# A change to a kernel

A Trainium2 kernel in raw Bass. Each change is traced through the code before it is run; then its result is given, and at the end why.

## The inputs

From the reference program:

~~~python
kernel_name = 'mk_decoder_postln_d1_seqx_r8_faa8b7'
~~~

The reference program's inputs, by name, type and shape:

~~~text
x: float32 [8, 256, 128]
ctx_1024: float32 [8, 256, 128]
L0_attn_ln_w: float32 [128]
L0_attn_ln_b: float32 [128]
L0_attn_W_in: float32 [128, 580]
L0_attn_dt_bias: float32 [4]
L0_attn_A_log: float32 [4]
L0_attn_D: float32 [4]
L0_attn_rms_w: float32 [256]
L0_attn_W_out: float32 [256, 128]
L0_xattn_Wq: float32 [128, 128]
L0_xattn_bq: float32 [128]
L0_xattn_Wk: float32 [128, 128]
L0_xattn_bk: float32 [128]
L0_xattn_Wv: float32 [128, 128]
L0_xattn_bv: float32 [128]
L0_xattn_Wo: float32 [128, 128]
L0_xattn_bo: float32 [128]
L0_ffn_gate_kernel: float32 [128, 8]
L0_ffn_w0: float32 [8, 128, 512]
L0_ffn_w1: float32 [8, 128, 512]
L0_ffn_wo: float32 [8, 512, 128]
~~~

## The kernel

This version passes the check below. Parts that the changes do not touch are left out, as marked.

~~~python
from contextlib import ExitStack
import itertools
import numpy as np
import concourse.bass as bass
from concourse import mybir
F32 = mybir.dt.float32
F32R = mybir.dt.float32r
I32 = mybir.dt.int32
U32 = mybir.dt.uint32
BF16 = mybir.dt.bfloat16
ACT = mybir.ActivationFunctionType
ALU = mybir.AluOpType
AX_X = mybir.AxisListType.X
P = 128
B = 8
S = 256
D = 128
NT = B * S // P
TPS = S // P
# ... lines 20 to 26 left out
AH = 16
HD = D // AH
GJ = 4
GR = AH // GJ
RING = 4
NP = 4
PAIRS_B = AH // 2
NPAIR = PAIRS_B * B
LEAD = 13
NE = 8
FF = 512
FC = FF // P
BANK = 512
TOPK = 2
T = B * S
# ... lines 42 to 48 stand in the diff
TILE_GROUPS = [slice(t, u) for t, u in zip([0, *FULL_TILES], [*FULL_TILES, SLOT_TILES])]
ROW, ROW_CODE, ROW_WEIGHT = D + 2, D, D + 1
EXPERT_ROWS = T + P
SLOT_ROWS = P + NE * EXPERT_ROWS
# ... lines 53 to 60 stand in the diff
GROUP = 4
TURNED_SUMS = 2
END_TILES, END_BY_ACT = (0, 2, 6, 10, 14, 16), 12
END_LAST = len(END_TILES) - 2
# ... lines 65 to 70 stand in the diff
SPLIT_LAG, ROWS_LAG = 0, 3
UNREAD_IN_MIX = {1: S, 4: S, 5: P, 8: 3 * P, 9: S, 13: 3 * P, 16: 3 * P, 17: 3 * P, 21: S, 24: 3 * P}
COLUMN_HALVES = (slice(0, P // 2), slice(P // 2, P))
def columns(*widths):
    ends = list(itertools.accumulate(widths))
# ... lines 76 to 85 left out
    def wait_ge(self, sem, value):
        if self.reached.get(id(sem), 0) < value:
            self.engine.wait_ge(sem, value)
            self.reached[id(sem)] = value
class Own:
    def __init__(self, queue, sem):
        self.queue, self.sem, self.n = queue, sem, 0
    def step(self, instruction):
        instruction.then_inc(self.sem, 1)
        self.n += 1
    def settle(self):
        self.queue.wait_ge(self.sem, self.n)
class Bank:
    def __init__(self, queue):
        self.queue, self.sem, self.value = queue, None, 0
    def freed_at(self, sem, value):
        self.sem, self.value = sem, value
    def wait(self):
        if self.sem is not None:
            self.queue.wait_ge(self.sem, self.value)
# ... lines 106 to 108 left out
    for stage, lag in LAGS:
# ... lines 110 to 114 left out
    for stage, lag in TILE_LAGS:
# ... lines 116 to 119 left out
    for (stage, lag), sooner in zip(AFTER, SOONER):
# ... lines 121 to 128 left out
AFTER = (
# ... lines 130 to 135 left out
    (whole("turn_heads"), 5),
    (half("divide", 1), 3),
    (half("divide", 0), 2),
    (half("evacuate", 1), 0),
)
# ... lines 141 to 149 stand in the diff
    5: (("divide", B - 1, 0),),
# ... lines 151 to 167 stand in the diff
def front_order():
    yield "norm_inputs", 0
    for i in range(NT + 1):
# ... lines 171 to 181 left out
        if g == 2:
            yield "unread", 1
    yield "unread", 3
# ... lines 185 to 215 stand in the diff
        exps = n if 0 <= n < NPAIR else None
        maxima = n + LEAD if 0 <= n + LEAD < NPAIR else None
        if exps is not None or maxima is not None:
            yield "scores", exps, maxima
        if exps is not None:
# ... lines 221 to 223 left out
        for stage, lag in (("split_maxima", SPLIT_LAG), ("maxima_out", ROWS_LAG)):
            b, late = divmod(n + LEAD + 1 - lag, PAIRS_B)
            if not late and 1 <= b <= B:
                yield stage, b - 1
        yield from (stage for stage in after_attention(n) if stage[0] in READY)
        weighed = quad - 1
        if 0 <= weighed < NPAIR // 2:
            yield "weigh", weighed, odd
            if odd and weighed % GR == GR // 2 - 1:
# ... lines 233 to 250 stand in the diff
    for h, half_tile in enumerate(expert_halves()):
        yield from END_HALVES.get(h, ())
        if 0 <= h - CLEAR_FROM < NE:
            yield "clear_rows", h - CLEAR_FROM
        yield from half_tile
HALF_SET, ZO_SET, E_SET, ZEROS_SET, VALS_ONES, ROUTE_CONSTS, W_OUT_SET = 1, 3, 4, 5, 6, 10, 12
ONE_SET, SP_IN, DT_READY, A_READY, AV_ZERO = 1, 2, 3, 4, 5
SP_EXP, SP_LN, NEG_A_EXP, CS_SET, DEC_SET = 1, 2, 3, 4, 7
SUMS_MM, CS_T = 1, 2
USED, SELECTED, ADDRESSED = 6, 7, 8
RANKED, ADDRESSES = 5, 6
SIGNALS = (
    "consts_g steps_pe steps_v steps_a own_v "
# ... lines 264 to 270 stand in the diff
).split()
ARRIVALS = (
    "rows0 rows1 rows2 rows3 ctx_g0 ctx_g1 w_first w_kv w_rest init_dram cs_out cs0 cs1 cs2 cs3 kw0 kw1 kr0 kr1 kr2 kr3 qw0 qw1 "
# ... lines 274 to 276 left out
def build(nc, A, out):
    ctx = ExitStack()
    with ctx:
# ... lines 280 to 282 left out
        def bank(n, k=1):
            return psum[:, n, :] if k == 1 else psum[:, n:n + k, :].rearrange("p k n -> p (k n)")
        s = {name: ctx.enter_context(nc.semaphore(f"s_{name}")) for name in SIGNALS}
        a = {name: ctx.enter_context(nc.semaphore(f"a_{name}")) for name in ARRIVALS}
        TE, V, C, G = nc.tensor, nc.vector, nc.scalar, nc.gpsimd
        EXPS, MAXIMA, AV, MISC, Y_SUMS, MIX = bank(0, 2), bank(2, 2), bank(4), bank(5), bank(6), bank(7)
        first, kv, rest = sb("first", [P, N_FIRST]), sb("kv", [P, N_KV]), sb("rest", [P, N_REST])
        ident, w_in, dt_bias = first[:, IDENT], first[:, W_IN], first[:, DT_BIAS]
        wk, wv, bv = kv[:, W_K], kv[:, W_V], kv[:, B_V]
        causal, after, before = rest[:, CAUSAL], rest[:, BELOW], rest[:, ABOVE]
        wq, wo, bo, d_skip, rms_w, gate = (rest[:, c] for c in (W_Q, W_O, B_O, D_SKIP, RMS_W, GATE))
        of_expert, spare_rows, iota = (rest[:, c] for c in (MASK, SPARE, IOTA))
# ... lines 295 to 326 left out
        count = sb("count", [P, NE])
# ... lines 328 to 332 left out
        gap_e = sb("gap_e", [P, TPS])
        place_u = sb("place_u", [P, 2, TOPK * TPS], U32)
        of_row = sb("of_row", [P, NE])
        rows_of = sb("rows_of", [P, 1])
        used_s = sb("used_s", [P, 1])
        used_b = sb("used_b", [P, 1], BF16)
        in_full = sb("in_full", [P, 1])
# ... lines 340 to 386 left out
        w_tile = sb("w_tile", [P, WS, UP_ALL * FF])
        xg = sb("xg", [P, XG, ROW])
        xT = sb("xT", [P, XT, D])
# ... lines 390 to 405 left out
        oT = r2_oT[:, S:2 * S]
# ... lines 407 to 409 left out
        sil = work[:, 0:2 * FF].rearrange("p (n c) -> p n c", n=2)
# ... lines 411 to 414 left out
        def probs(n):
# ... lines 416 to 430 left out
        def sums_turned(t):
            return (AV, MISC)[t]
        def second_slot(n):
            return n - LEAD > LAST_MIXER and (n - LEAD - LAST_MIXER) % 2 == 1
# ... lines 435 to 449 stand in the diff
            y, turned = bank(6 + i % 2)[:, 0:D], bank(6 + i % 2)[:, D:2 * D]
            return y, turned
        def end_rows(g):
            return a["ctx_g0" if g == END_LAST else f"rows{g}"]
        def all_scattered(q):
            for r in range(Y_RING):
                q.wait_ge(a[f"y_out{r}"], 16 * len(range(r, SLOT_TILES, Y_RING)))
        def sync_program():
# ... lines 458 to 469 left out
            for i, dram in enumerate((q_dram, k_dram)):
                SY.dma_start(dram.rearrange("b p c q -> p c b q")[:, 3],
                             zo[:, i, :].unsqueeze(1).to_broadcast([P, B, S])).then_inc(a["init_dram"], 16)
            q.wait_ge(s["consts_g"], ZEROS_SET)
            SY.dma_start(slots_dram[0:P, :], zeros[:, :]).then_inc(a["init_dram"], 16)
            def keys_values(b):
                slot = b % 2
                head, rest = (split_k[:, slot, i, :].bitcast(F32) for i in range(2))
                q.wait_ge(s["key_hi"], b + 1)
                SY.dma_start(k_dram[b, :, 0:3:2, :], head.unsqueeze(1).to_broadcast([P, 2, S])).then_inc(a[f"kw{slot}"], 16)
                q.wait_ge(s["key_lo"], b + 1)
                SY.dma_start(k_dram[b, :, 1, :], rest).then_inc(a[f"kw{slot}"], 16)
            def query(b):
                slot = b % 2
# ... lines 484 to 509 left out
            def sums():
# ... lines 511 to 519 left out
            def clear_rows(e):
# ... lines 521 to 528 left out
            def load_tile(i):
                q.wait_ge(s["steps_v"], tile_ready(i))
# ... lines 531 to 538 left out
            def load_weights(n):
# ... lines 540 to 542 left out
            def load_down(e):
# ... lines 544 to 546 left out
            stages = dict(keys_values=keys_values, query=query, load_keys=load_keys, load_queries=load_queries,
                          maxima_out=maxima_out, load_weights=load_weights, load_down=load_down, sums=sums, load_sums=load_sums,
                          clear_rows=clear_rows, load_tile=load_tile)
# ... lines 550 to 561 left out
        def tensor_program():
            q = Queue(nc.tensor)
            misc, mix_bank = Bank(q), Bank(q)
            misc.freed_at(s["fall"], TURNED_SUMS)
            def turn_normed(t):
                slot = t % 2
# ... lines 568 to 571 left out
            def project(t):
                slot = t % 2
# ... lines 574 to 586 left out
            def keys_values(b):
                slot = b % 2
# ... lines 589 to 609 left out
            def sums():
# ... lines 611 to 699 left out
            def turn_x1(b):
                q.wait_ge(s["x1"], TPS * b + 2)
                mix_bank.wait()
# ... lines 703 to 706 left out
            def query(b):
                mix_bank.wait()
                q.wait_ge(s["x1T"], b + 1)
                TE.matmul(MIX[:, S:2 * S], wq[:, :], x1T[:, :], start=True, stop=True).then_inc(s["q_mm"], 1)
                mix_bank.freed_at(s["split_lo"], b + 1)
            def maximum(n, k, i):
                b, pr = divmod(n, PAIRS_B)
                ring, (r, half) = b % RING, divmod(pr, 2)
                j = 2 * half + i
                rows_j = slice(32 * j, 32 * j + 32)
                return TE.matmul(maxima_of(n)[:, i * BANK + k * S:i * BANK + (k + 1) * S],
                                 queries[rows_j, ring, r, k * P:(k + 1) * P], keys[rows_j, ring, r, :],
                                 start=True, stop=True, tile_position=(32 * j, 0))
            def exponent(n, k, i):
                b, pr = divmod(n, PAIRS_B)
                ring, (r, half) = b % RING, divmod(pr, 2)
                j = 2 * half + i
                rows_j = slice(32 * j, 32 * j + 32)
                return TE.matmul(EXPS[:, i * BANK + k * S:i * BANK + (k + 1) * S],
                                 keys[rows_j, ring, r, k * P:(k + 1) * P], queries[rows_j, ring, r, :],
                                 start=True, stop=True, tile_position=(32 * j, 0))
            def scores(n, later):
                if later is not None:
                    b = later // PAIRS_B
# ... lines 731 to 737 stand in the diff
                    q.wait_ge(s["score"], GROUP)
                if n is not None:
                    b = n // PAIRS_B
                    q.wait_ge(a[f"mr{b % RING}"], MAX_ROWS * (b // RING + 1))
# ... lines 742 to 758 stand in the diff
                for k in range(TPS):
                    m = TE.transpose(MISC[0:2 * AH, k * P:(k + 1) * P],
                                     nm_parts[:, k].rearrange("p j i r -> p (j i r)").bitcast(F32), ident)
                m.then_inc(s["nm_t"], 1)
                misc.freed_at(s["nm_out"], b + 1)
            def weigh(quad, k):
                b, r = divmod(quad, GR)
                if k == 0:
                    q.wait_ge(s["probs"], 2 * quad + 2)
                    q.wait_ge(s["steps_v"], AV_ZERO)
                    q.wait_ge(s["av_lo"], (quad // 2 + 1) // 2)
                    q.wait_ge(s["av_hi"], quad // 2 // 2)
# ... lines 771 to 774 left out
                if k == 1:
                    m.then_inc(s["av_mm"], 1)
            def divide(b, half):
                q.wait_ge(s["av_lo"], b + 1)
                q.wait_ge(s["av_hi"], b + 1)
                misc.wait()
                for g in range(4):
                    m = TE.transpose(MISC[:, g * P:(g + 1) * P], avT[:, g * S + half * P:g * S + (half + 1) * P], ident)
                m.then_inc(s["heads_t"], 1)
                misc.freed_at(s["o_norm"], TPS * b + half + 1)
            def turn_heads(b):
                q.wait_ge(s["o_norm"], TPS * b + 2)
                misc.wait()
# ... lines 788 to 801 left out
            def split_x2(b):
                misc.wait()
# ... lines 804 to 810 left out
            def gate_top(b):
                misc.wait()
# ... lines 813 to 819 left out
            def rank_chosen(b):
                q.wait_ge(s["chosen"], b + 1)
                q.wait_ge(s["consts_g"], ROUTE_CONSTS)
                misc.wait()
                for t in range(TPS):
                    for u in range(t):
                        TE.matmul(MISC[:, t * NE:(t + 1) * NE], ones_b[:, :], chosen[:, u, :], start=u == 0, stop=False)
                    TE.matmul(MISC[:, t * NE:(t + 1) * NE], before_b[:, :], chosen[:, t, :], start=t == 0, stop=True)
                for t in range(TPS):
                    m = TE.matmul(MISC[:, TPS * NE:(TPS + 1) * NE], ones_b[:, :], chosen[:, t, :],
                                  start=t == 0, stop=t == TPS - 1)
                m.then_inc(s["rank_mm"], 1)
                misc.freed_at(s["counted"], b + 1)
# ... lines 833 to 882 stand in the diff
                                  start=c == 0, stop=c == FC - 1)
                m.then_inc(s["down_mm"], 1)
            front = dict(turn_normed=turn_normed, project=project,
                         turn_bc=turn_bc, sums=sums, score_tiles=score_tiles, unread=unread)
            for stage, *at in front_order():
                if stage in front:
                    front[stage](*at)
            middle = dict(turn_context=turn_context, keys_values=keys_values, unread_step=unread_step, unread_in_mix=unread_in_mix, mix_matrix=mix_matrix, mix=mix, turn_mixed=turn_mixed, mix_project=mix_project,
# ... lines 891 to 897 stand in the diff
        def vector_program():
            q = Queue(nc.vector)
            own = Own(q, s["own_v"])
            def norm_inputs(g):
# ... lines 902 to 911 left out
                for t in tt:
                    V.tensor_scalar(xn[:, t, :], x_in[:, t, :], mv[:, t, 0:1], rstd[:, t:t + 1],
                                    ALU.subtract, ALU.mult).then_inc(s["xn"], 1)
            def project(t):
# ... lines 916 to 918 left out
                V.tensor_tensor(dts[:, t, :], pb[:, DZ:DIN], dt_bias[:, :], ALU.add).then_inc(s["dts"], 1)
            def keys_values(b):
                slot = b % 2
                q.wait_ge(s["key_hi"], b + 1)
                V.scalar_tensor_tensor(split_k[:, slot, 1, :], bank(1)[:, 0:S], kv[:, B_K],
                                       split_k[:, slot, 0, :].bitcast(F32), ALU.add, ALU.subtract).then_inc(s["key_lo"], 1)
# ... lines 925 to 944 left out
                V.scalar_tensor_tensor(sp_d[:, :], dts_flat, -1.0, dts_flat, ALU.mult, ALU.min).then_inc(s["steps_v"], 1)
# ... lines 946 to 960 left out
                V.scalar_tensor_tensor(dts_flat, dts_flat, 0.0, sp_l[:, :], ALU.max, ALU.add).then_inc(s["steps_v"], 1)
# ... lines 962 to 978 left out
            def mix(t):
                b, k = divmod(t, TPS)
                bb, ring = b % 2, t % 4
                add = skip[:, ring].rearrange("p h c -> p (h c)")
                q.wait_ge(s["y_mm"], t + 1)
                if k == 1:
# ... lines 985 to 993 left out
                    add = yoff[:, :]
# ... lines 995 to 997 left out
                V.tensor_tensor(y[:, bb, k, :], Y_SUMS[:, 0:DI], add, ALU.add).then_inc(s["y_sum"], 1)
            def mix_residual(b):
# ... lines 1000 to 1003 left out
                for k in range(TPS):
                    V.scalar_tensor_tensor(r1[:, bb, k, :], MIX[:, k * D:(k + 1) * D], rms[:, bb, k:k + 1],
                                           x_in[:, TPS * b + k, :], ALU.mult, ALU.add).then_inc(s["r1"], 1)
# ... lines 1007 to 1012 left out
            def mix_norm(b):
                bb = b % 2
                q.wait_ge(s["ln1"], b + 1)
                for k in range(TPS):
                    V.tensor_scalar(x1[:, TPS * b + k, :], r1[:, bb, k, :], mv1[:, bb, k, 0:1], rs1[:, bb, k:k + 1],
                                    ALU.subtract, ALU.mult).then_inc(s["x1"], 1)
            def query(b):
                slot = b % 2
                q.wait_ge(s["split_hi"], b + 1)
                V.scalar_tensor_tensor(split_qk[:, slot, 1, :], MIX[:, S:2 * S], kv[:, B_Q],
                                       split_qk[:, slot, 0, :].bitcast(F32), ALU.add, ALU.subtract).then_inc(s["split_lo"], 1)
            def maxima(n):
                b, pr = divmod(n, PAIRS_B)
                r, half = divmod(pr, 2)
# ... lines 1027 to 1034 stand in the diff
                    q.wait_ge(s["heads_t"], TPS * b)
                    q.wait_ge(a["init_dram"], INIT)
                    V.tensor_copy(avT[:, BANK:], AV).then_inc(s["av_hi"], 1)
            def divide(b, half):
                av = MISC.rearrange("p (r j c) -> p r j c", r=GR, c=32)
                q.wait_ge(s["heads_t"], TPS * b + half + 1)
                q.wait_ge(s["o_norm"], TPS * b + half)
                own.step(V.reciprocal(rec[:, :].rearrange("p (r j) -> p r j", r=GR), av[:, :, :, HD]))
                own.settle()
                q.wait_ge(s["o_t"], b)
                V.tensor_tensor(o_sb[:, half, :].rearrange("p (j r d) -> p r j d", r=GR, d=HD), av[:, :, :, 0:HD],
                                rec[:, :].rearrange("p (r j) -> p r j", r=GR).unsqueeze(3).to_broadcast([P, GR, GJ, HD]),
                                ALU.mult).then_inc(s["o_norm"], 1)
            def out_project(b):
                q.wait_ge(s["wo_mm"], b + 1)
                q.wait_ge(s["x1"], TPS * (b + 1))
                q.wait_ge(s["x2"], TPS * b)
                V.tensor_tensor(r2, MISC[:, 0:S].rearrange("p (k d) -> p k d", k=TPS), x1[:, TPS * b:TPS * b + TPS, :],
                                ALU.add).then_inc(s["r2"], 1)
# ... lines 1054 to 1059 left out
            def x2_norm(b):
                q.wait_ge(s["ln2"], b + 1)
                q.wait_ge(s["r1"], TPS * (b + 1))
                for k in range(TPS):
                    V.tensor_scalar(x2[:, TPS * b + k, :], r2[:, k, :], mv2[:, k, 0:1], rs2[:, k:k + 1],
                                    ALU.subtract, ALU.mult).then_inc(s["x2"], 1)
            def gate_top(b):
                q.wait_ge(s["gate_mm"], b + 1)
                V.tensor_copy(logit[:, :, :].rearrange("p t e -> p (t e)"), MISC[:, 0:TPS * NE]).then_inc(s["logit"], 1)
# ... lines 1069 to 1075 left out
            def choose(b):
# ... lines 1077 to 1084 left out
                V.tensor_tensor(chosen[:, :, :], choice[:, 0], choice[:, 1], ALU.add).then_inc(s["chosen"], 1)
            def rank_chosen(b):
# ... lines 1087 to 1089 left out
                scratch = MISC[:, S:S + 2 * P]
                placed, gap_sum, share = scratch[:, 0:TPS * NE], scratch[:, P:P + TPS], scratch[:, P + 8:P + 8 + TPS]
                places = scratch[:, P + 16:P + 16 + TOPK * TPS]
                q.wait_ge(s["rank_mm"], b + 1)
                q.wait_ge(s["consts_g"], ROUTE_CONSTS)
                q.wait_ge(s["counted"], b)
# ... lines 1096 to 1102 stand in the diff
                                         placed.rearrange("p (t e) -> p t e", e=NE).unsqueeze(1).to_broadcast([P, TOPK, TPS, NE]),
                                         ALU.mult))
                own.settle()
                q.wait_ge(a[f"slots{b % 2}"], 16 * TOPK * TPS * (b // 2))
                own.step(V.tensor_reduce(places, picked[:, :, :, :].rearrange("p k t e -> p (k t) e"), AX_X, ALU.add))
                own.step(V.tensor_copy(row[:, 0, :, ROW_WEIGHT], share))
                own.step(V.tensor_tensor(row[:, 1, :, ROW_WEIGHT], gap_e[:, :], share, ALU.mult))
                own.step(V.scalar_tensor_tensor(row[:, :, :, ROW_CODE].rearrange("p k t -> p (k t)"), placed[:, 0:TOPK * TPS], 0.0,
                                                codes[:, b], ALU.mult, ALU.add))
                own.settle()
                own.step(V.tensor_copy(place_u[:, b % 2], places))
                own.settle()
                V.tensor_tensor(count[:, :], count[:, :], total, ALU.add).then_inc(s["counted"], 1)
            def count_tiles(part):
# ... lines 1117 to 1134 stand in the diff
                q.wait_ge(s["steps_pe"], 2 * part + RANKED)
                own.step(V.tensor_copy(slot_tile[:, :], ranks))
# ... lines 1137 to 1154 stand in the diff
                own.step(V.tensor_tensor(scatter_u[:, i:i + 1], xg[:, i % XG, ROW_CODE:ROW_CODE + 1], spare_rows[:, i:i + 1],
                                         ALU.max))
            def down(i):
# ... lines 1158 to 1160 left out
                V.scalar_tensor_tensor(y_slot[:, i % Y_RING, :], shared(i)[0], xg[:, i % XG, ROW_WEIGHT:ROW], xg[:, i % XG, 0:D],
                                       ALU.mult, ALU.add).then_inc(s["y_add"], 1)
            V.memset(one[:, :], 1.0).then_inc(s["steps_v"], 1)
            front = dict(project=project, rotate=rotate, norm_inputs=norm_inputs, softplus=softplus,
                         score_tiles=score_tiles)
            for stage, *at in front_order():
                if stage in front:
                    front[stage](*at)
            middle = dict(keys_values=keys_values, mix_matrix=mix_matrix, mix=mix, mix_residual=mix_residual, mix_norm=mix_norm,
                          query=query, maxima=maxima, evacuate=evacuate,
# ... lines 1171 to 1177 stand in the diff
            for g, tt in end_groups():
                q.wait_ge(end_rows(g), 16 + 32)
                own.step(V.tensor_tensor(x2[:, tt, :], y_back[0][:, tt, :], y_back[1][:, tt, :], ALU.add))
                own.settle()
# ... lines 1182 to 1187 left out
                V.tensor_scalar(rs_u[:, tt], mv[:, tt, 1], 1.0, 4 * 1e-5, ALU.mult, ALU.add).then_inc(s["end_var"], 1)
                if g < END_LAST:
                    V.tensor_scalar(end_mean[:, tt], mv[:, tt, 0], -1.0, None, ALU.mult).then_inc(s["end_in"], 1)
            for t in range(END_BY_ACT, NT):
# ... lines 1192 to 1195 left out
                V.tensor_scalar(x2[:, t, :], x2[:, t, :], mv[:, t, 0:1], rstd[:, t:t + 1],
                                ALU.subtract, ALU.mult).then_inc(s["out_dve"], 1)
        def scalar_program():
            q = Queue(nc.scalar)
            C.dma_start(first[:, :], A["first"]).then_inc(a["w_first"], 16)
            C.dma_start(kv[:, :], A["kv"]).then_inc(a["w_kv"], 16)
            C.preload_act_table_set("silu_and_others")
            def turn_normed(t):
                slot = t % 2
# ... lines 1205 to 1216 left out
            def keys_values(b):
                slot = b % 2
# ... lines 1219 to 1234 left out
            def sums():
# ... lines 1236 to 1242 left out
            def mix_exps(t):
                wide = cs_wide[:, t % 4].rearrange("p h l -> p (h l)")
                if t < TURNED_SUMS:
                    q.wait_ge(s["steps_pe"], CS_T + t + 1)
                    for h in range(NH):
                        fall = C.activation(cs_wide[:, t, h, :], sums_turned(t)[:, h * P:(h + 1) * P], ACT.Relu,
                                            scale=-1.0, bias=cs[:, t, h:h + 1])
# ... lines 1250 to 1280 left out
            def query(b):
                slot = b % 2
                q.wait_ge(s["q_mm"], b + 1)
                q.wait_ge(a[f"qw{slot}"], 32 * (b // 2))
                C.activation(split_qk[:, slot, 0, :], MIX[:, S:2 * S], ACT.Identity, bias=kv[:, B_Q]).then_inc(s["split_hi"], 1)
            def maxima_out(b):
                q.wait_ge(s["nm_t"], b + 1)
                if b:
                    q.wait_ge(a[f"mr{(b - 1) % RING}"], MAX_ROWS * ((b - 1) // RING + 1))
                C.activation(nm_rows[:, :], MISC[0:2 * AH, 0:S], ACT.Identity).then_inc(s["nm_out"], 1)
            def exps(n):
                q.wait_ge(s["exp_mm"], n + 1)
                q.wait_ge(s["av_mm"], n // 2 - 1)
                q.wait_ge(s["y_mm"], EARLY_TILES)
                for r in range(2):
                    q.wait_ge(a[f"kw{r}"], 32 * B // 2)
                C.activation(probs(n).rearrange("p j k q -> p (j k q)"), EXPS, ACT.Exp,
                             scale=SCALE).then_inc(s["probs"], 1)
            def evacuate(b, half):
                if half == 0:
                    q.wait_ge(s["av_mm"], GR * b + GR // 2)
                    q.wait_ge(s["heads_t"], TPS * b)
                    q.wait_ge(a["init_dram"], INIT)
                    C.activation(avT[:, 0:BANK], AV, ACT.Identity).then_inc(s["av_lo"], 1)
            def turn_heads(b):
                q.wait_ge(s["o_t"], b + 1)
                q.wait_ge(s["wo_mm"], b)
                C.activation(oT, MISC[:, 0:S], ACT.Identity).then_inc(s["oT"], 1)
            def split_x2(b):
                q.wait_ge(s["x2_t"], b + 1)
                q.wait_ge(s["gate_mm"], b)
                C.activation(x2T[:, :], MISC[:, 0:S], ACT.Identity).then_inc(s["x2T"], 1)
                q.wait_ge(s["x2"], TPS * (b + 1))
# ... lines 1314 to 1321 stand in the diff
                C.activation(xT[:, i % XT, :], shared(i)[1], ACT.Identity).then_inc(s["xT"], 1)
            def expert_weights(i):
                q.wait_ge(s["steps_v"], tile_ready(i))
                q.wait_ge(a["w_up"], 16 * PIECES)
                q.wait_ge(s["up_mm"], i - WS + 1)
# ... lines 1327 to 1345 stand in the diff
            all_scattered(q)
            for g, tt in end_groups():
                C.dma_start(y_back[1][:, tt, :], y_rows(1)[:, tt, :]).then_inc(end_rows(g), 16)
# ... lines 1349 to 1355 left out
        def pool_program():
            q = Queue(nc.gpsimd)
            own = Own(q, s["own_g"])
            def norm_inputs(g):
# ... lines 1360 to 1368 left out
                for t in range(4 * g, 4 * g + 4):
                    G.tensor_scalar(xn[:, t, :], x_in[:, t, :], mv[:, t, 0:1], rstd[:, t:t + 1],
                                    ALU.subtract, ALU.mult).then_inc(s["xn"], 1)
# ... lines 1372 to 1422 left out
                G.tensor_copy(nm_parts[:, :, :, 0, :], raw).then_inc(s["nm_split"], 1)
                q.wait_ge(s["nm_split"], 2 * b + 1)
                G.tensor_tensor(nm_parts[:, :, :, 1, :], raw, nm_parts[:, :, :, 0, :].bitcast(F32), ALU.subtract).then_inc(s["nm_split"], 1)
# ... lines 1426 to 1446 left out
            def down(i):
# ... lines 1448 to 1467 left out
            middle = dict(mask_decays=mask_decays, scale_inputs=scale_inputs, mix=mix, turn_mixed=turn_mixed,
                          mix_residual=mix_residual, out_project=out_project, split_maxima=split_maxima, choose=choose, place_chosen=place_chosen,
                          down=down)
# ... lines 1471 to 1488 left out
def shape_constants():
# ... lines 1490 to 1493 left out
    slot = np.arange(SLOT_TILES)[None, :]
# ... lines 1495 to 1508 left out
    for at, value in parts:
# ... lines 1510 to 1536 left out
~~~

## The check

Each version is built for the chip and then run in the instruction-level simulator with its race detector on. The run must end, and the outputs must be finite and agree with the reference within bounds. A version can fail by a data race, a semaphore race, a deadlock, NaN or inf, wrong values, a read of memory that it has not written, or a refusal by the build. The simulator fills memory that was never written with NaN and refuses most reads of bytes that still belong to an earlier tile. The race detector takes semaphore waits and drains, with what follows from them, as order. Queue order serves between TensorE's matmuls and transposes, except in the row-tile case below; on another engine it does not order a compute instruction's write after an earlier compute instruction's read, whatever the distance. It also counts as data races, when nothing orders them, two engines on one PSUM bank and 32-partition quadrant, reads included; two matmuls from different row tiles of one tiling mode into one bank and quadrant; and two Pool instructions in which different Q7 cores both read or both write the same 16 partitions, the cores being counted from each operand's start partition. A wait on an engine's compute instruction covers its earlier compute instructions. Most reads of SBUF or PSUM bytes last written under another tensor's name are refused, padding included.

## Change 1, to the kernel above

~~~diff
--- before.py
+++ after.py
@@ -42,7 +42,7 @@
 SLOT_TILES = TOPK * T // P + NE - 1
 LT = T // P
 PAIRS = T * TOPK
-FULL_BATCHES = (5, 7)
+FULL_BATCHES = (4, 5, 7)
 FULL_TILES = [-(-(b * S * TOPK - NE * (P - 1)) // P) for b in FULL_BATCHES]
 LAST_PART = len(FULL_BATCHES)
 PART_BATCHES = (*FULL_BATCHES, B)
@@ -53,8 +53,10 @@
 UP_ALL = 2 * FF // FF
 PIECES = 2 * NE
 XG, AHEAD = 8, 4
-XT, TURNED_AHEAD, DOWN_LAG, HS = 3, 2, 3, 4
+XT, TURNED_AHEAD, DOWN_LAG, HS = 3, 2, 1, 3
 WS = 3
+EARLY, EARLY_STEPS = 3, 3
+FIRST_EARLY = NPAIR - EARLY * EARLY_STEPS
 SCALE = 1.0 / float(np.sqrt(np.float32(HD)))
 LEADS_IN = 33
 FIRST_TILES, FIRST_PACE, PACE = 7, 3, 4
@@ -65,6 +67,8 @@
 LAGS = (('load_queries', 12), ('query', 11), ('turn_x1', 10), ('mix_norm', 9), ('mix_residual', 7), ('mix_project', 7), ('turn_mixed', 6))
 TILE_LAGS = (('mix_square', 5), ('mix', 3), ('mix_matrix', 0), ('mix_exps', -1), ('scale_inputs', -5), ('mask_decays', -3), ('load_sums', -10))
 ALL_MAXIMA = NPAIR - LEAD
+TANH_AT = -20
+IN_HALVES = tuple(range(LEAD + 2, 46, 4))
 KEYS_FROM = -LEADS_IN
 EARLY_TILES = 7
 FIRST_STEP, UNREAD_FROM = -LEADS_IN - 10, -LEADS_IN
@@ -141,9 +145,8 @@
 SOONER = (10, 9, 9, 7, 6, 5, 4, 3, 2, 0)
 SOON_FROM = B - 2
 CHOSEN_BY_POOL = 3
-COUNTED = PAIRS_B * FULL_BATCHES[0] + 1 + 15
 END_HALVES = {
-    0: (("silu_table",), ("weigh", NPAIR // 2 - 1, 0), ("split_x2", B - 2)),
+    0: (("weigh", NPAIR // 2 - 1, 0), ("split_x2", B - 2)),
     1: (("weigh", NPAIR // 2 - 1, 1), ("evacuate", B - 1, 1)),
     2: (("rank_chosen", B - 3), ("place_chosen", B - 3)),
     4: (("gate_top", B - 2), ("choose", B - 2)),
@@ -151,17 +154,17 @@
     6: (("divide", B - 1, 1),),
     7: (("rank_chosen", B - 2), ("place_chosen", B - 2)),
     9: (("turn_heads", B - 1),),
-    10: (("count_tiles", 1),),
+    10: (("count_tiles", 2),),
     11: (("out_project", B - 1),),
-    12: (("rank_tiles", 1),),
+    12: (("rank_tiles", 2),),
     13: (("x2_norm", B - 1),),
-    14: (("place_tiles", 1),),
+    14: (("place_tiles", 2),),
     15: (("split_x2", B - 1),),
     17: (("gate_top", B - 1), ("choose", B - 1)),
     19: (("rank_chosen", B - 1), ("place_chosen", B - 1)),
-    21: (("count_tiles", 2),),
-    22: (("rank_tiles", 2),),
-    23: (("place_tiles", 2),),
+    21: (("count_tiles", 3),),
+    22: (("rank_tiles", 3),),
+    23: (("place_tiles", 3),),
 }
 CLEAR_FROM = 23
 LAST_MIXER = tile_step(NT - 1) + LAGS[0][1]
@@ -185,31 +188,47 @@
     yield "score_tiles",
     yield "sums",
 def expert_halves():
-    for i in range(SLOT_TILES + DOWN_LAG):
+    for i in range(EARLY, SLOT_TILES + DOWN_LAG):
         first, second = [], []
         if i + AHEAD < SLOT_TILES:
             first.append(("load_tile", i + AHEAD))
         if i < SLOT_TILES:
-            first.append(("up", i))
-        if i >= DOWN_LAG:
-            second.append(("down", i - DOWN_LAG))
+            first.extend((("up_gate", i), ("up", i)))
+        if i + TURNED_AHEAD < SLOT_TILES:
+            first.append(("expert_weights", i + TURNED_AHEAD))
+        second.append(("down", i - DOWN_LAG))
         if i + TURNED_AHEAD < SLOT_TILES:
             second.append(("turn_x2", i + TURNED_AHEAD))
-            second.append(("expert_weights", i + TURNED_AHEAD))
         yield first
         yield second
 def tiles_step(n):
-    for stage, lag in (("count_tiles", 1), ("rank_tiles", 2), ("place_tiles", 3)):
-        if n == COUNTED + lag:
-            yield stage, 0
-    if n == NPAIR - 4:
+    for part in range(2):
+        for stage, lag in (("count_tiles", 1), ("rank_tiles", 2), ("place_tiles", 3)):
+            if n == PAIRS_B * FULL_BATCHES[part] + 1 + 15 + lag:
+                yield stage, part
+    if n == FIRST_EARLY - 3:
         for i in range(AHEAD):
             yield "load_tile", i
-    if n == NPAIR - 2:
+    if n == FIRST_EARLY - 2:
+        yield "expert_weights", 0
+    if n == FIRST_EARLY - 1:
         for i in range(TURNED_AHEAD):
             yield "turn_x2", i
-            yield "expert_weights", i
+        yield "expert_weights", 1
         yield "expert_of", 0
+    i, third = divmod(n - FIRST_EARLY, EARLY_STEPS)
+    if i < 0:
+        return
+    if third == 0:
+        yield "load_tile", i + AHEAD
+        yield "up_gate", i
+    elif third == 1:
+        yield "up", i
+        yield "expert_weights", i + TURNED_AHEAD
+    else:
+        if i >= DOWN_LAG:
+            yield "down", i - DOWN_LAG
+        yield "turn_x2", i + TURNED_AHEAD
 def middle_order():
     for n in range(FIRST_STEP, NPAIR):
         quad, odd = divmod(n, 2)
@@ -233,18 +252,24 @@
                 yield "evacuate", weighed // GR, 0
         yield from (stage for stage in after_attention(n) if stage[0] not in READY)
         yield from mixer_step(n)
+        if n == TANH_AT:
+            yield "tanh_table",
         b, second = divmod(n - KEYS_FROM, 2)
         if 0 <= b < B:
             yield ("keys_values" if second else "turn_context"), b
-        e, kind = divmod(n - LAST_MIXER - 4, 3)
+        e, odd = divmod(n - LAST_MIXER - 4, 2)
         if 0 <= e < NE:
-            yield ("load_down", e) if kind == 2 else ("load_weights", 2 * e + kind)
+            if odd:
+                yield "load_down", e
+            else:
+                yield "load_weights", 2 * e
+                yield "load_weights", 2 * e + 1
         yield from tiles_step(n)
         if 0 <= b < B and second:
             pass
-        elif UNREAD_FROM <= n < 4 and n != 2 or n >= ALL_MAXIMA - 1:
+        elif UNREAD_FROM <= n < 4 and n != 2 or ALL_MAXIMA - 1 <= n < FIRST_EARLY:
             yield "unread_step", n
-        elif n % PAIRS_B == GR - 1:
+        elif n % PAIRS_B == GR - 1 and n < FIRST_EARLY:
             yield "unread_step", n
         if n in UNREAD_IN_MIX:
             yield "unread_in_mix", UNREAD_IN_MIX[n]
@@ -264,7 +289,7 @@
     "var own_g rstd xn xn_t hT proj_mm proj dts rot ctx_t cT kv_mm key_hi key_lo split_hi split_lo valsb "
     "bc_t bcT score_mm score diff fall xdt skip xdec decay mat state_mm state off_mm "
     "y_mm y_sum y_gated sq yT_t yT rms_in rms out_mm r1 ln1_var ln1_in ln1 x1 x1_t x1T "
-    "q_mm max_mm nmax nm_split nm_t nm_out exp_mm probs av_mm av_lo av_hi heads_t o_norm o_t oT wo_mm "
+    "q_mm max_mm max_half nmax nm_split nm_t nm_out exp_mm probs av_mm av_lo av_hi heads_t o_norm o_t oT wo_mm "
     "r2 ln2_var ln2_in ln2 x2 x2_t x2T rows_x2 gate_mm logit ge topped chosen rank_mm counted "
     "xg_t xT w_tile gate_up up_mm sil hid down_mm y_add "
     "end_var end_in end_scaled end_ln out_act out_dve"
@@ -435,15 +460,10 @@
         def maxima_of(n):
             return bank(6, 2) if second_slot(n) else MAXIMA
         def up_bank(i, j):
-            return bank(2 * ((i + 1) % 2) + j)
+            return bank(2 + j) if i < EARLY else bank(2 * ((i - EARLY + 1) % 2) + j)
         def tile_sums(part):
-            sums = bank(2) if part == 0 else MISC
-            at = sums[0:1, P:P + 2 * P].rearrange("p (i c) -> p i c", i=2)[:, :, 0:len(range(SLOT_TILES)[TILE_GROUPS[part]])]
-            return sums[:, 0:1], at
-        def tile_counts(part):
-            if part:
-                return count[:, :], used_s[:, :]
-            return bank(2)[:, 2 * NE:3 * NE], bank(2)[:, NE:NE + 1]
+            at = MISC[0:1, P:P + 2 * P].rearrange("p (i c) -> p i c", i=2)[:, :, 0:len(range(SLOT_TILES)[TILE_GROUPS[part]])]
+            return MISC[:, 0:1], at
         def tile_ready(i):
             return 3 * sum(i >= n for n in FULL_TILES) + ADDRESSED
         def shared(i):
@@ -731,7 +751,12 @@
                     q.wait_ge(a[f"qr{b % RING}"], 64 * (b // RING + 1))
                     q.wait_ge(a[f"kr{b % RING}"], 64 * (b // RING + 1))
                     slots = 2 if later - LEAD > LAST_MIXER else 1
-                    q.wait_ge(s["nmax"], later - slots + 1)
+                    before = later - slots
+                    if before in IN_HALVES:
+                        q.wait_ge(s["nmax"], before)
+                        q.wait_ge(s["max_half"], IN_HALVES.index(before) + 1)
+                    else:
+                        q.wait_ge(s["nmax"], before + 1)
                     if second_slot(later):
                         q.wait_ge(s["y_sum"], NT)
                         mix_bank.wait()
@@ -742,17 +767,20 @@
                     q.wait_ge(s["probs"], n)
                     q.wait_ge(s["valsb"], NT)
                     q.wait_ge(s["key_lo"], B)
-                for k in range(TPS):
-                    for i in range(2):
-                        last = k == TPS - 1 and i == 1
-                        if n is not None:
-                            m = exponent(n, k, i)
-                            if last:
-                                m.then_inc(s["exp_mm"], 1)
-                        if later is not None:
-                            m = maximum(later, k, i)
-                            if last:
-                                m.then_inc(s["max_mm"], 1)
+                by_bank = later is not None and later - 1 in IN_HALVES
+                for first, second in itertools.product(range(2), range(2)):
+                    k, i = (second, first) if by_bank else (first, second)
+                    last = first == 1 and second == 1
+                    if by_bank and first == 1 and second == 0:
+                        q.wait_ge(s["nmax"], later)
+                    if n is not None:
+                        m = exponent(n, k, i)
+                        if last:
+                            m.then_inc(s["exp_mm"], 1)
+                    if later is not None:
+                        m = maximum(later, k, i)
+                        if last:
+                            m.then_inc(s["max_mm"], 1)
             def maxima_out(b):
                 q.wait_ge(s["nm_split"], 2 * (b + 1))
                 misc.wait()
@@ -833,50 +861,48 @@
             def rank_tiles(part):
                 q.wait_ge(s["steps_v"], 3 * part + USED)
                 q.wait_ge(s["consts_g"], ROUTE_CONSTS)
-                if part == 0:
-                    q.wait_ge(s["nmax"], NPAIR)
-                else:
-                    misc.wait()
+                misc.wait()
                 TE.matmul(tile_sums(part)[0], before_b[:, :], used_b[:, :], start=True, stop=True).then_inc(s["steps_pe"], 1)
-                if part:
-                    misc.freed_at(s["steps_v"], 3 * part + SELECTED)
+                misc.freed_at(s["steps_v"], 3 * part + SELECTED)
             def place_tiles(part):
                 at, tiles_of = tile_sums(part)[1], TILE_GROUPS[part]
                 q.wait_ge(s["steps_v"], 3 * part + SELECTED)
-                if part:
-                    misc.wait()
-                    misc.freed_at(s["steps_v"], 3 * part + ADDRESSED)
+                misc.wait()
+                misc.freed_at(s["steps_v"], 3 * part + ADDRESSED)
                 TE.matmul(at[:, 0, :], rest[:, EXPERT_OFFSET], to_slots[:, tiles_of], start=True, stop=True)
                 TE.matmul(at[:, 1, :], rest[:, ROW_BASE], to_slots[:, tiles_of], start=True, stop=True).then_inc(s["steps_pe"], 1)
             def turn_x2(i):
                 q.wait_ge(a[f"g{i % XG}"], 16 * (i // XG + 1))
                 q.wait_ge(s["nmax"], NPAIR)
                 q.wait_ge(s["xT"], i - 1)
-                q.wait_ge(s["y_add"], i - 2 * TURNED_AHEAD - 1)
+                q.wait_ge(s["y_add"], i - TURNED_AHEAD - DOWN_LAG)
                 TE.transpose(shared(i)[1], xg[:, i % XG, 0:D], ident).then_inc(s["xg_t"], 1)
             expert_at = {}
             def expert_of(i):
                 q.wait_ge(s["steps_v"], tile_ready(i))
                 expert_at[i] = TE.value_load(tile_at[0:1, 0, i:i + 1], min_val=0, max_val=(NE - 1) * FF)
+            def up_half(i, j):
+                for c in range(FC):
+                    m = TE.matmul(up_bank(i, j)[:, c * P:(c + 1) * P],
+                                  w_tile[:, i % WS, j * FF + c * P:j * FF + (c + 1) * P], xT[:, i % XT, :],
+                                  start=True, stop=True)
+                return m
+            def up_gate(i):
+                q.wait_ge(s["xT"], i + 1)
+                q.wait_ge(s["hid"], i if i <= EARLY else i - 1)
+                q.wait_ge(s["w_tile"], i + 1)
+                if i == EARLY + 1:
+                    q.wait_ge(s["probs"], NPAIR)
+                up_half(i, 0).then_inc(s["gate_up"], 1)
+                if i + 1 < SLOT_TILES:
+                    expert_of(i + 1)
             def up(i):
-                q.wait_ge(s["xT"], i + 1)
-                q.wait_ge(s["hid"], i - 1)
-                q.wait_ge(s["w_tile"], i + 1)
-                if i == 1:
-                    q.wait_ge(s["probs"], NPAIR)
-                for j, done in enumerate(("gate_up", "up_mm")):
-                    for c in range(FC):
-                        m = TE.matmul(up_bank(i, j)[:, c * P:(c + 1) * P],
-                                      w_tile[:, i % WS, j * FF + c * P:j * FF + (c + 1) * P], xT[:, i % XT, :],
-                                      start=True, stop=True)
-                    m.then_inc(s[done], 1)
-                    if j == 0 and i + 1 < SLOT_TILES:
-                        expert_of(i + 1)
+                up_half(i, 1).then_inc(s["up_mm"], 1)
             def down(i):
                 yb, _ = shared(i)
                 q.wait_ge(s["hid"], i + 1)
                 q.wait_ge(a["w_down"], 16 * NE)
-                q.wait_ge(s["xT"], min(i + 2 * TURNED_AHEAD + 1, SLOT_TILES))
+                q.wait_ge(s["xT"], min(i + TURNED_AHEAD + 1, SLOT_TILES))
                 q.wait_ge(s["y_add"], i - 1)
                 for c in range(FC):
                     m = TE.matmul(yb, hidT[:, i % HS, c * P:(c + 1) * P], all_down[:, c * D:][:, bass.ds(expert_at[i], D)],
@@ -891,7 +917,7 @@
                           turn_x1=turn_x1, query=query, scores=scores, maxima_out=maxima_out, weigh=weigh,
                           divide=divide, turn_heads=turn_heads, out_project=out_project, split_x2=split_x2,
                           gate_top=gate_top, rank_chosen=rank_chosen, rank_tiles=rank_tiles, place_tiles=place_tiles,
-                          turn_x2=turn_x2, expert_of=expert_of, up=up, down=down)
+                          turn_x2=turn_x2, expert_of=expert_of, up_gate=up_gate, up=up, down=down)
             for stage, *at in middle_order():
                 if stage in middle:
                     middle[stage](*at)
@@ -1027,8 +1053,12 @@
                 most = nm[:, b % 2].rearrange("p k (j r) -> p j k r", r=GR)[:, 2 * half:2 * half + 2, :, r]
                 q.wait_ge(s["max_mm"], n + 1)
                 q.wait_ge(s["nm_split"], 2 * (b - 1))
-                V.tensor_reduce(most, maxima_of(n).rearrange("p (j k q) -> p j k q", j=2, k=TPS), AX_X, ALU.max,
-                                negate=True).then_inc(s["nmax"], 1)
+                scores_of = maxima_of(n).rearrange("p (j k q) -> p j k q", j=2, k=TPS)
+                if n in IN_HALVES:
+                    V.tensor_reduce(most[:, 0], scores_of[:, 0], AX_X, ALU.max, negate=True).then_inc(s["max_half"], 1)
+                    V.tensor_reduce(most[:, 1], scores_of[:, 1], AX_X, ALU.max, negate=True).then_inc(s["nmax"], 1)
+                    return
+                V.tensor_reduce(most, scores_of, AX_X, ALU.max, negate=True).then_inc(s["nmax"], 1)
             def evacuate(b, half):
                 if half:
                     q.wait_ge(s["av_mm"], GR * (b + 1))
@@ -1096,7 +1126,7 @@
                 q.wait_ge(s["ge"], 2 * (b + 1))
                 own.step(V.tensor_tensor(placed.rearrange("p (t e) -> p t e", e=NE), ranks,
                                          count[:, :].unsqueeze(1).to_broadcast([P, TPS, NE]), ALU.add))
-                own.step(V.tensor_scalar(gap_sum, gap_e[:, :], 0.5, 0.5, ALU.mult, ALU.add))
+                own.step(V.tensor_scalar(gap_sum, gap_e[:, :], 1.0, 1.0, ALU.mult, ALU.add))
                 own.settle()
                 own.step(V.reciprocal(share, gap_sum))
                 own.step(V.tensor_tensor(picked[:, :, :, :], choice[:, :, :, :],
@@ -1117,18 +1147,14 @@
                 q.wait_ge(s["counted"], PART_BATCHES[part])
                 if part == LAST_PART:
                     own.step(V.tensor_copy(clear_at[:, :], count[:, :]))
-                counts, used = tile_counts(part)
-                if part == 0:
-                    own.step(V.tensor_copy(counts, count[:, :]))
-                own.settle()
-                own.step(V.tensor_tensor(of_row[:, :], of_expert, counts, ALU.mult))
+                own.step(V.tensor_tensor(of_row[:, :], of_expert, count[:, :], ALU.mult))
                 own.settle()
                 own.step(V.tensor_reduce(rows_of[:, :], of_row[:, :], AX_X, ALU.add))
                 own.settle()
                 first_row = rest[:, ROW_BASE if part == LAST_PART else FULL_BASE]
-                own.step(V.tensor_scalar(used, rows_of[:, :], first_row, in_full[:, :], ALU.is_gt, ALU.subtract))
-                own.settle()
-                V.tensor_copy(used_b[:, :], used).then_inc(s["steps_v"], 1)
+                own.step(V.tensor_scalar(used_s[:, :], rows_of[:, :], first_row, in_full[:, :], ALU.is_gt, ALU.subtract))
+                own.settle()
+                V.tensor_copy(used_b[:, :], used_s[:, :]).then_inc(s["steps_v"], 1)
             def rank_tiles(part):
                 ranks, tiles_of = tile_sums(part)[0], TILE_GROUPS[part]
                 n = tiles_of.stop - tiles_of.start
@@ -1137,18 +1163,22 @@
                 own.settle()
                 q.wait_ge(s["r2"], FULL_BATCHES[0])
                 V.scalar_tensor_tensor(to_slots[:, tiles_of], iota[:, 0:n], slot_tile[:, :],
-                                       tile_counts(part)[1].to_broadcast([P, n]), ALU.is_equal, ALU.mult).then_inc(s["steps_v"], 1)
+                                       used_s[:, :].to_broadcast([P, n]), ALU.is_equal, ALU.mult).then_inc(s["steps_v"], 1)
                 if part < LAST_PART:
                     q.wait_ge(s["steps_v"], 3 * part + SELECTED)
                     own.step(V.tensor_reduce(in_full[:, :], to_slots[:, 0:tiles_of.stop], AX_X, ALU.add))
             def place_tiles(part):
                 q.wait_ge(s["steps_pe"], 2 * part + ADDRESSES)
                 V.tensor_copy(tile_at[:, :, TILE_GROUPS[part]], tile_sums(part)[1]).then_inc(s["steps_v"], 1)
+            def up_gate(i):
+                slot = i % 2
+                q.wait_ge(s["sil"], i + 1)
+                own.step(V.scalar_tensor_tensor(sil[:, slot, :], sil[:, slot, :], 1.0, up_bank(i, 0), ALU.add, ALU.mult))
             def up(i):
                 slot = i % 2
-                q.wait_ge(s["sil"], i + 1)
                 q.wait_ge(s["up_mm"], i + 1)
                 q.wait_ge(s["down_mm"], i - HS + 1)
+                own.settle()
                 V.tensor_tensor(hidT[:, i % HS, :], sil[:, slot, :], up_bank(i, 1), ALU.mult).then_inc(s["hid"], 1)
             def turn_x2(i):
                 q.wait_ge(a[f"g{i % XG}"], 16 * (i // XG + 1))
@@ -1171,7 +1201,7 @@
                           divide=divide, out_project=out_project, x2_norm=x2_norm, gate_top=gate_top, choose=choose,
                           rank_chosen=rank_chosen, count_tiles=count_tiles,
                           rank_tiles=rank_tiles, place_tiles=place_tiles,
-                          up=up, turn_x2=turn_x2, down=down)
+                          up_gate=up_gate, up=up, turn_x2=turn_x2, down=down)
             for stage, *at in middle_order():
                 if stage in middle:
                     middle[stage](*at)
@@ -1314,8 +1344,8 @@
                 q.wait_ge(a[f"slots{b % 2}"], 16 * TOPK * TPS * (b // 2))
                 C.activation(rows[:, b % 2, :, :, 0:D], x2[:, TPS * b:TPS * b + TPS, :].unsqueeze(1).to_broadcast([P, TOPK, TPS, D]),
                              ACT.Identity).then_inc(s["rows_x2"], 1)
-            def silu_table():
-                C.preload_act_table_set("silu_and_others")
+            def tanh_table():
+                C.preload_act_table_set("exp_and_others")
             def turn_x2(i):
                 q.wait_ge(s["xg_t"], i + 1)
                 q.wait_ge(s["up_mm"], i - XT + 1)
@@ -1327,19 +1357,19 @@
                 at = C.value_load(tile_at[0:1, 0, i:i + 1], min_val=0, max_val=(NE - 1) * FF)
                 C.activation(w_tile[:, i % WS, :], all_up[:, bass.ds(at * UP_ALL, UP_ALL * FF)],
                              ACT.Identity).then_inc(s["w_tile"], 1)
-            def up(i):
+            def up_gate(i):
                 slot = i % 2
                 q.wait_ge(s["gate_up"], i + 1)
                 q.wait_ge(s["hid"], i - 1)
-                C.activation(sil[:, slot, :], up_bank(i, 0), ACT.Silu).then_inc(s["sil"], 1)
+                C.activation(sil[:, slot, :], up_bank(i, 0), ACT.Tanh, scale=0.5).then_inc(s["sil"], 1)
             front = dict(turn_normed=turn_normed, project=project,
                          softplus=softplus, turn_bc=turn_bc, sums=sums)
             for stage, *at in front_order():
                 if stage in front:
                     front[stage](*at)
             middle = dict(turn_context=turn_context, keys_values=keys_values, mix_exps=mix_exps, mix_matrix=mix_matrix, mix_square=mix_square, turn_mixed=turn_mixed, turn_x1=turn_x1, query=query, maxima_out=maxima_out, exps=exps, evacuate=evacuate,
-                          turn_heads=turn_heads, split_x2=split_x2, silu_table=silu_table,
-                          turn_x2=turn_x2, expert_weights=expert_weights, up=up)
+                          turn_heads=turn_heads, split_x2=split_x2, tanh_table=tanh_table,
+                          turn_x2=turn_x2, expert_weights=expert_weights, up_gate=up_gate)
             for stage, *at in middle_order():
                 if stage in middle:
                     middle[stage](*at)
~~~

### Trace

1. Hunks in order.
- `FULL_BATCHES` becomes (4, 5, 7); `FULL_TILES`, `TILE_GROUPS` and `LAST_PART` follow.
- `DOWN_LAG` goes 3 to 1 and `HS` 4 to 3; `EARLY`, `EARLY_STEPS`, `FIRST_EARLY`, `TANH_AT` and `IN_HALVES` are new.
- `END_HALVES` parts are renumbered and the silu table load goes.
- `expert_halves` starts at `EARLY`; `tiles_step` runs three tiles inside attention; weight loads are packed closer.
- `max_half` semaphore; `up_bank` and `tile_sums` move (banks 2, 3, MISC); `tile_counts` goes.
- `scores` and `maxima` work by bank; PE `up` splits into `up_gate` and `up`; waits on `xT`, `y_add` and `hid` change.
- The share constants go 0.5 to 1.0; `count_tiles` uses `count` and `used_s`; DVE gains `up_gate`; ACT uses Tanh with scale 0.5.

2. Numbers. `NPAIR` = 64, `SLOT_TILES` = 4096/128 + 7 = 39. `FULL_TILES`: ceil(1032/128) = 9, ceil(1544/128) = 13, ceil(2568/128) = 21. Groups are 0:9, 9:13, 13:21, 21:39, and `LAST_PART` = 3. `FIRST_EARLY` = 64 - 9 = 55.

3. Is the arithmetic still right? Tanh gives (tanh(x/2) + 1)·x = 2·silu(x). The share falls from 2/(1+gap) to 1/(1+gap), so the product is unchanged. The DVE instruction has one PSUM input, `up_bank(i, 0)`, and SBUF `sil`. ACT's read is ordered before it by `s["sil"]`, and `own.settle()` stands before `up` reads the result. ACT's reuse of a slot waits `hid >= i - 1`, which covers tile i-2. Closed.

4. Half maxima. `IN_HALVES` = 15, 19, ..., 43. For later = 16, `before` = 15: PE waits nmax >= 15 and max_half >= 1, writes both k halves of bank 2, then waits nmax >= 16 before bank 3. DVE reads `scores_of[:, 0]` (bank 2) and then `[:, 1]` (bank 3). For later = 43 or 44 the same holds. Could two slots with `before` in the set skip the wait on bank 3? That needs later <= 45 with later - 13 > `LAST_MIXER`. `tile_step` is left out; the list's limit 46 fits a `LAST_MIXER` of 32, where two slots start at later = 46 with before = 44. No fault shows in the printed lines.

5. Tile parts. Part 0 counts, ranks and places at n = 49, 50, 51, part 1 at 57, 58, 59, parts 2 and 3 at h = 10/12/14 and 21/22/23. PE's MISC writes follow `misc.wait()` and are freed at SELECTED and ADDRESSED. In `count_tiles` the removed settle guarded the PSUM copy. `in_full` from the last `rank_tiles` is covered by the settle after `of_row`, and `used_s` by the wait on SELECTED. Thresholds `3 * part + ADDRESSED` reach 17, equal to `tile_ready(21)` = 8 + 9. Closed.

6. Early tiles. Loads 0..3 come at n = 52, weights 0 at 53, turns 0, 1 at 54, then `up_gate(0)` at 55. The list continues without a gap: loads 4, 5, 6, weights 2, 3, 4, turns 2, 3, 4, downs 0, 1. `expert_halves` begins at i = 3 with load 7, weights 5, down 2, turn 5. Banks: tiles 0..3 all use 2 and 3, with `hid >= i` up to i = 3; tile 4 takes banks 0 and 1 after `probs >= 64`; tile 5 waits hid >= 4, which covers tile 3. The maxima are out of banks 2 and 3, because `turn_x2` earlier on PE waited nmax >= 64. Closed.

7. Shared banks 6 and 7. `turn_x2(i)` waits y_add >= i - 3, so y of tile i-4 (same parity) is read; the later down i-3 is in the other bank. `down(i)` waits xT >= i + 3, which covers the turn of tile i+2, issued a step earlier. `hidT` with `HS` = 3: `up(i)` waits down_mm >= i - 2, so tile i-3 is out. Closed. What else lives in `work`, now holding `sil` from n = 55, is left out.

8. Does `load_tile(13)` hang? It waits `tile_ready(13)` = 14, from `place_tiles(2)` at h = 14. The load sits at i = 9, h = 2·(9 - 3) = 12. The sync queue stops there until DVE gets to h = 14. Before that, other engines use tiles up to 11 or so, loaded at i = 7. Nothing they need is behind it, so it is a delay only.

9. Now the last part against the clears. `CLEAR_FROM = 23` is unchanged, and `if 0 <= h - CLEAR_FROM < NE: yield "clear_rows", h - CLEAR_FROM` gives e = 0..7 at h = 23..30. Tile 21 is the first of the last group. Its load is at i = 17. Before the change that was h = 34, four halves after the last clear. Now i starts at 3, so it is h = 2·(17 - 3) = 28. At h = 28 the order is `clear_rows(5)`, then `load_tile(21)`; `clear_rows(6)` and `clear_rows(7)` come at h = 29 and 30.

10. Which queue holds both? `clear_rows=clear_rows, load_tile=load_tile` are in the sync program's `stages`, and no other printed dictionary has `clear_rows`. So, in the order the list gives, the sync queue meets the load of tile 21 before two of the clears.

11. Does the load need them? Tiles of the last part include the partly filled ones. Rows past an expert's count are never scattered to; the start writes only `slots_dram[0:P, :]`, and `clear_at` copies `count` for the clears in the last part. Which expert tile 21 belongs to is known only from `tile_at` at run time, so a static wait for fewer than all eight clears would not be safe. The Trainium skill's DMA page states that a DMA reading what an earlier DMA wrote must wait on that DMA's completion semaphore, with the full increment. A load that respects this waits for all eight clears.

12. The bodies of `load_tile` after its first wait and of `clear_rows` are left out. If the load waits for eight clears, the sync sequencer stands at `load_tile(21)` and never issues clears 6 and 7: it waits on its own later instructions. If it waits for less, tiles from 21 on can read rows that are not cleared, or race with the clears. Neither branch passes on what the printed order shows. Tile 22 is loaded at h = 30, after `clear_rows(7)`, so only tile 21 is caught, which suffices.

13. Remaining places. Weight loads end 15 steps after `LAST_MIXER + 4`; with 32 that is n = 51, before `expert_weights(0)` at 53. `tanh_table` only loads a set; `ACT.Exp` and `ACT.Tanh` share `exp_and_others` by the Trainium skill's ScalarE page. Nothing here comes sooner than step 9.

14. Weighing. The bank, semaphore and arithmetic changes close. The one place that does not is the six-half shift of the loads against a `CLEAR_FROM` that stayed. Since the earlier order put every clear before the first load that depends on it, a wait for all of them was harmless there and would now be a cycle on one queue, the same on every schedule. The forecast is a hang of the sync queue at `load_tile(21)`; a race or unwritten read is the lesser alternative.

Verdict before the run: it deadlocks (chance of passing: 15 in 100).

### Result

The version deadlocked.

~~~text
DeadlockException: Deadlock detected!
simulate(): machine quiescent with 8 timeline(s) still parked — deadlock:
  Core 0: SP waits for an instruction of its own.
  Core 0: SP is stuck at I-693 (EventSemaphore, just before kernel.py:557): a_init_dram (Sem209) is 144 and must be >= 176. SP I-721 (DMACopy, kernel.py:543) would add 16, but comes 10 instructions after this wait, on the same engine; 1 more instruction would add to it.
  Core 0: PE is stuck at I-3901 (EventSemaphore, just before kernel.py:879): a_g5 (Sem240) is 32 and must be >= 48. SP I-707 (DMACopy, kernel.py:558) would add 16, but comes 5 instructions after I-693, where SP is stuck; 2 more instructions would add to it.
  Core 0: ACT is stuck at I-7491 (Activation, kernel.py:1352): s_xg_t (Sem185) is 21 and must be >= 22. PE I-3902 (Matmult, kernel.py:879) would add 1, but comes 1 instruction after I-3901, where PE is stuck; 17 more instructions would add to it.
  Core 0: DVE is stuck at I-6136 (TensorTensor, kernel.py:1185): a_g5 (Sem240) is 32 and must be >= 48. SP I-707 (DMACopy, kernel.py:558) would add 16, but comes 5 instructions after I-693, where SP is stuck; 2 more instructions would add to it.
  Core 0: PL is stuck at I-8473 (RegisterMove, just before kernel.py:1479): s_y_add (Sem193) is 19 and must be >= 20. DVE I-6144 (TensorScalarPtr, kernel.py:1191) would add 1, but comes 5 instructions after I-6136, where DVE is stuck; 19 more instructions would add to it.
~~~

## Trying a fix

Steps 9 to 12 found it. `a_init_dram` at 144 is three start writes plus clears 0 to 5; the 176 that SP awaits before `load_tile(21)` (`a_g5`, 21 % 8) needs all eight. Clears 6 and 7 stand behind it. `CLEAR_FROM` must put clear 7 no later than half 28.

~~~diff
--- before.py
+++ after.py
@@ -167,5 +167,5 @@
     23: (("place_tiles", 3),),
 }
-CLEAR_FROM = 23
+CLEAR_FROM = 21
 LAST_MIXER = tile_step(NT - 1) + LAGS[0][1]
 def front_order():
~~~

Clears now stand at halves 21 to 28, and within half 28 `clear_rows(7)` is yielded before `load_tile(21)`, so 176 is reachable. Clear 0 likely waits for `count_tiles(3)`, which DVE meets at half 21; the loads through tile 17 are already issued, enough to get there. No wait is removed. What remains is a race or wrong value in left-out lines, such as the use of `work`, that the deadlock may have hidden. Chance of passing: 80 in 100.

The patched version passed the check.

The run confirms that with all eight clears placed by half 28 the load of tile 21 gets its count; the patched version was not run on a chip. The patch cures the fault and gives up no part of the change. SP now meets clear 0 two halves sooner; that it waits for `count_tiles(3)` was a guess at left-out lines. Lowering `AHEAD` to 3 would move the load to half 30 instead, untested.

## Why change 1 failed

The rule comes from the code and the message: a queue cannot pass a wait that its own later instructions must satisfy. Before the change the load of tile 21 stood at h = 34, four halves after the last clear, so the same wait was harmless. A chip would hang too, since the sequencer issues in program order (not run).

The trace in hindsight. Step 9 decided it, with step 10 placing both stages on the sync queue. The result settles step 12's open branch: the load does wait for all eight clears. Step 12 rested on a left-out body, and step 11 inferred the wait from the clears' purpose; the patched version's pass agrees with both.

One false step: step 4, "For later = 43 or 44 the same holds". With one slot, later = 43 has `before` = 42, which is not in `IN_HALVES`, and `later - 1 in IN_HALVES` is false, so it takes the ordinary path; 44 is the half case. Step 4's `LAST_MIXER` of 32 and step 13's n = 51 were guesses. Step 12's lesser alternative, a race or uncleared rows, did not occur.

To carry over. When a change shifts one stage's loop start on an in-order queue, recompute the position of each stage scheduled by a fixed constant on the same queue, and check that every increment a shifted wait needs from that queue itself is still issued before it. Increments from other queues may come later, as long as those queues can reach them without passing this wait.
